# A change to a kernel

A Trainium2 kernel in Tile. Each change is traced through the code before it is run; then its result is given, and at the end why.

## The inputs

From the reference program:

~~~python
kernel_name = 'mk_adj_resnorm_d4_adj_64_5ca39a'
~~~

The reference program's inputs, by name, type and shape:

~~~text
x: float32 [8, 2048, 64]
adj: float32 [2048, 2048]
L0_gnn_embedding: float32 [2048, 16]
L0_gnn_weight: float32 [16, 3, 64, 64]
L0_gnn_bias: float32 [16, 64]
L1_gnn_H: float32 [2048, 64]
L1_gnn_W: float32 [64, 64]
L1_gnn_W_ind: float32 [64, 64]
L1_gnn_a_node: float32 [64]
L1_gnn_a_gn: float32 [64]
L1_gnn_a_ge: float32 [64]
L1_gnn_fcW: float32 [64, 128]
L1_gnn_fcb: float32 [128]
L1_gnn_av: float32 [128]
L2_gnn_weight_self: float32 [64, 64]
L2_gnn_weight_neighbor: float32 [64, 64]
L2_gnn_bias: float32 [64]
L3_gnn_W: float32 [64, 64]
~~~

## The kernel

This version passes the check below. Parts that the changes do not touch are left out, as marked.

~~~python
from contextlib import ExitStack, contextmanager
import concourse.bass as bass
from concourse import mybir
import concourse.tile as tile
from concourse.masks import make_identity
from concourse._compat import with_exitstack
F32 = mybir.dt.float32
F32R = mybir.dt.float32r
AF = mybir.ActivationFunctionType
ALU = mybir.AluOpType
AX = mybir.AxisListType
PSUM = bass.MemoryType.PSUM
DRAM = bass.MemoryType.DRAM
B, N, C, E, D, K, J = 8, 2048, 64, 64, 16, 3, 128
P = 128
NT = N // P
# ... lines 17 to 25 left out
    def __init__(self, tiles, per=1):
        self.tiles, self.per = tiles, per
# ... lines 28 to 36 left out
def kernel_body(
# ... lines 38 to 42 left out
    emb: bass.AP,
    embt: bass.AP,
    w0: bass.AP,
    bias0: bass.AP,
# ... lines 47 to 50 left out
    a_node: bass.AP,
    a_gn: bass.AP,
    a_ge: bass.AP,
    fcw: bass.AP,
    fcb: bass.AP,
    av: bass.AP,
    w2s: bass.AP,
    w2n: bass.AP,
    bias2: bass.AP,
    w3t: bass.AP,
    out: bass.AP,
):
    nc = tc.nc
    const = ctx.enter_context(tc.tile_pool(name="const", bufs=1))
    ident = const.tile([P, P], F32, tag="ident", name="ident")
    make_identity(nc, ident)
    ones = const.tile([P, P], F32, tag="ones", name="ones")
    nc.vector.memset(ones, 1.0)
    eps_t = const.tile([P, 1], F32, tag="eps", name="eps_t")
    nc.vector.memset(eps_t, EPS)
    flag = const.tile([P, 1], mybir.dt.int32, tag="flag", name="flag")
    cols_of = {
        k: const.tile([P, NT], F32, tag=k, name=k)
        for k in ("s1", "s2", "sdeg", "dinv", "dinv2", "sdinv")
    }
    def buffer(pool, k, name, per=1):
        return Tiles(
            [pool.tile([P, BC], F32, tag=f"b{k}_{t}", name=f"{name}_{t}") for t in range(NT)], per
        )
    def b_view(t2):
        return t2.rearrange("p (b c) -> p b c", b=B)
    def bcast(small):
        return small.unsqueeze(2).to_broadcast([P, B, C])
    def swapped(t2, bq):
        return t2[:, 4 * bq * C:4 * (bq + 1) * C].rearrange("p (l h c) -> p h l c", l=2, h=2)
    def layernorm(ln, r, dst, name, swap=False, mhalf=None):
        r3 = b_view(r)
        s = ln([P, B], "s", f"s_{name}")
        nc.vector.tensor_reduce(s, r3, AX.X, ALU.add)
        nc.vector.scalar_tensor_tensor(
            r3, bcast(s), -1.0 / C, r3, op0=ALU.mult, op1=ALU.add
        )
        sq = ln([P, BC], "sq", f"sq_{name}")
        nc.scalar.activation(sq, r, AF.Square, scale=C ** -0.5)
        var = ln([P, B], "var", f"var_{name}")
        nc.vector.tensor_reduce(var, b_view(sq), AX.X, ALU.add)
        rstd = ln([P, B], "rstd", f"rstd_{name}")
        if mhalf is not None:
            nc.vector.tensor_scalar(var, var, EPS, None, op0=ALU.add)
            nc.gpsimd.tensor_tensor(rstd, var, mhalf, ALU.pow)
        else:
            std = ln([P, B], "std", f"std_{name}")
            nc.scalar.activation(std, var, AF.Sqrt, bias=eps_t)
            nc.vector.reciprocal(rstd, std)
        if not swap:
            nc.vector.tensor_tensor(b_view(dst), r3, bcast(rstd), ALU.mult)
            return
        for bq in range(2):
            nc.vector.tensor_tensor(
                swapped(dst, bq),
                r[:, 4 * bq * C:4 * (bq + 1) * C].rearrange("p (h l c) -> p h l c", h=2, l=2),
                rstd[:, 4 * bq:4 * bq + 4].rearrange("p (h l o) -> p h l o", h=2, o=1)
                .to_broadcast([P, 2, 2, C]),
                ALU.mult,
            )
    def transpose(dst, src):
        nc.tensor.matmul(dst, src, ident, start=True, stop=True, is_transpose=True)
# ... lines 118 to 124 stand in the diff
        for h in range(halves):
            nc.scalar.dma_start(t[h * n:(h + 1) * n], vec.rearrange("(f o) -> f o", o=1))
        return t
    def poly_sum(ps_p, srcs, w_sb, emb_sb, j, ncols, r3):
        for bq in range(2):
            for dq in range(4):
                pp = ps_p.tile([P, 2, 2, 4 * C], F32, tag="pp", name=f"pp_{j}_{bq}_{dq}")
                for pl in range(2):
                    for k, src in enumerate(srcs):
                        for h in range(2):
                            rs = slice(h * 64, (h + 1) * 64)
                            nc.tensor.matmul(
                                pp[:, h, pl, :],
                                src[rs, 2 * bq + pl, ncols],
                                w_sb[rs, k, dq * 4 * C:(dq + 1) * 4 * C],
                                start=k == 0,
                                stop=k == K - 1,
                            )
                ppv = pp.rearrange("p h l (d o) -> p (h l) d o", d=4)
                rb = r3[:, 4 * bq:4 * bq + 4, :]
                for dd in range(4):
                    d = 4 * dq + dd
                    nc.vector.scalar_tensor_tensor(
                        rb, ppv[:, :, dd, :], emb_sb[:, j, d:d + 1], rb,
                        op0=ALU.mult, op1=ALU.add,
                    )
    @contextmanager
    def program_order():
        traced = nc.cur_bb.bb.instructions
        before = traced[-1]
        yield
        start = next(k for k in reversed(range(len(traced))) if traced[k] is before) + 1
        last = {}
        for ins in traced[start:]:
            if ins.engine in (
                mybir.EngineType.PE, mybir.EngineType.DVE, mybir.EngineType.Activation,
                mybir.EngineType.Pool,
            ):
                if ins.engine in last:
                    tc.add_manual_dep(
                        ins, last[ins.engine].name,
                        mybir.DependencyInfo(
                            mybir.DependencyClass.NoSync, mybir.DependencyReason.DATA
                        ),
                        reason="program_order",
                    )
                last[ins.engine] = ins
# ... lines 172 to 182 stand in the diff
        nc.gpsimd.dma_start(pm, hyp.rearrange("(t p) e -> p t e", p=P))
        nc.vector.tensor_scalar(pm, pm, 0.0, None, op0=ALU.is_gt)
        wa = box[0:C, NT * E:NT * E + C]
        nc.gpsimd.dma_start(wa, w1)
        an = box[0:C, NT * E + C:NT * E + 2 * C]
        nc.gpsimd.dma_start(an, a_node.partition_broadcast(C))
        avc = box[:, NT * E + 2 * C:NT * E + 2 * C + 1]
        nc.gpsimd.dma_start(avc, av.rearrange("(f o) -> f o", o=1))
        cnt = box[:, 1200:1200 + NT]
        nc.vector.tensor_reduce(cnt, pm, AX.X, ALU.add)
        part = box[:, 1300:1300 + NT + E + 3]
        nc.vector.memset(part, 0.0)
        nc.vector.tensor_scalar(part[:, 0:NT], cnt, -3.0, 0.0, op0=ALU.add, op1=ALU.max)
        nc.vector.tensor_reduce(
            part[:, NT:NT + E], pm.rearrange("p t e -> p e t"), AX.X, ALU.add
        )
        nc.vector.tensor_scalar(cnt, cnt, 1.0, None, op0=ALU.is_lt)
        nc.vector.tensor_reduce(part[:, NT + E:NT + E + 1], cnt, AX.X, ALU.add)
        nc.vector.scalar_tensor_tensor(
            part[:, NT + E + 1:NT + E + 2], avc, -1.0, avc, op0=ALU.mult, op1=ALU.max
        )
        sq = part[0:C, NT + E + 2:NT + E + 3]
        nc.vector.tensor_tensor(wa, wa, an, ALU.mult)
        nc.vector.tensor_reduce(sq, wa, AX.X, ALU.add)
        nc.vector.tensor_tensor(sq, sq, sq, ALU.mult)
        tot = tot[:, 0:NT + E + 3]
        nc.tensor.matmul(tot, ones, part, start=True, stop=True)
        good = box[:, 1400:1400 + NT + E + 3]
        for lo, hi, bound, op in (
            (0, NT, 128.5, ALU.is_lt),
            (NT, NT + E, 0.5, ALU.is_gt),
            (NT + E, NT + E + 1, 0.5, ALU.is_lt),
            (NT + E + 1, NT + E + 2, 40.0, ALU.is_lt),
            (NT + E + 2, NT + E + 3, 25.0, ALU.is_lt),
        ):
            nc.vector.tensor_scalar(good[:, lo:hi], tot[:, lo:hi], bound, None, op0=op)
        ok = const.tile([P, 1], F32, tag="ok", name="ok")
        nc.vector.tensor_reduce(ok, good, AX.X, ALU.min)
        return ok
    scr = ctx.enter_context(tc.tile_pool(name="scr", bufs=1, space=DRAM))
    masks = [scr.tile([P, NT, P], F32, tag=f"m{j}", name=f"mask_{j}") for j in range(NT)]
    kept = [scr.tile([P, BC], F32, tag=f"k{j}", name=f"kept_{j}") for j in range(NT)]
    def first_product(own, pre, rawp, mskp, y_hi, y_lo, sb):
        x_hi, x_lo = buffer(own, 0, "x_hi"), buffer(own, 1, "x_lo")
        with tc.tile_pool(name="acc0", bufs=7, space=PSUM) as ps_acc, tc.tile_pool(
            name="sm0", bufs=1, space=PSUM
        ) as ps_s:
# ... lines 230 to 236 stand in the diff
                    j = 4 * g + 2 * h + t
                    nc.scalar.copy(r_(x_hi[:, j, :]), raw[:, t, :])
                    nc.vector.tensor_tensor(
                        r_(x_lo[:, j, :]), raw[:, t, :], x_hi[:, j, :], ALU.subtract
                    )
            for q in range(NQ):
                qc = slice(q * QW, (q + 1) * QW)
                accs = [
                    ps_acc.tile([P, BC], F32, tag="acc", name=f"y1p_{4 * q + jj}")
                    for jj in range(4)
                ]
                kks = [q] + [kk for kk in range(4) if kk != q]
                dg = pre.tile([P, 4, P], F32, tag="dg", name=f"dg_{q}")
                for i, kk in enumerate(kks):
                    for h in range(2):
                        raw = rawp.tile([P, 2, QW], F32, tag="raw", name=f"raw_{q}_{kk}_{h}")
                        nc.sync.dma_start(raw, at[q, kk][:, 2 * h:2 * h + 2, :])
                        if q == 0:
                            split_x(kk, h)
                        m = mskp.tile([P, 2, QW], F32, tag="m", name=f"m_{q}_{kk}_{h}")
                        nc.vector.tensor_scalar(r_(m), raw, 0.0, None, op0=ALU.is_gt)
                        if i == 0:
                            for t in range(2):
                                jj = 2 * h + t
                                nc.vector.tensor_tensor(
                                    dg[:, jj, :], raw[:, t, jj * P:(jj + 1) * P], ident, ALU.mult
                                )
                        for t in range(2):
                            mt = 4 * kk + 2 * h + t
                            for jj in range(4):
                                for part in (x_hi, x_lo):
                                    nc.tensor.matmul(
                                        accs[jj],
                                        r_(m[:, t, jj * P:(jj + 1) * P]),
                                        r_(part[:, mt, :]),
                                        start=i + h + t == 0 and part is x_hi,
                                        stop=i == 3 and h + t == 2 and part is x_lo,
                                    )
                    if i == 0:
                        sp = ps_s.tile([P, QW], F32, tag="sp", name=f"sp_{q}")
                        nc.tensor.matmul(
                            sp, ones, dg.rearrange("p j n -> p (j n)"), start=True, stop=True
                        )
                        nc.scalar.copy(sb[:, qc], sp)
                        sp = ps_s.tile([P, QW], F32, tag="sp", name=f"sc_{q}")
                        for jj in range(4):
                            j = 4 * q + jj
                            nc.tensor.matmul(
                                sp[:, jj:jj + 1], sb[0:1, j * P:(j + 1) * P], ones[0:1, 0:1],
                                start=True, stop=True,
                            )
                        nc.vector.tensor_copy(cols_of["s1"][:, 4 * q:4 * q + 4], sp[:, 0:4])
                for jj in range(4):
                    j = 4 * q + jj
                    s = cols_of["s1"][:, j:j + 1]
                    nc.scalar.activation(r_(y_hi[:, j, :]), accs[jj], AF.Copy, scale=s)
                    nc.vector.scalar_tensor_tensor(
                        r_(y_lo[:, j, :]), accs[jj], s, y_hi[:, j, :],
                        op0=ALU.mult, op1=ALU.subtract,
                    )
                if q == 0:
                    box = pre.tile([P, 4 * QW], F32, tag="box", name="flagbox")
                    sp = ps_s.tile([P, QW], F32, tag="sp", name="flagp")
                    ok = lists_flag(box, sp)
            nc.vector.tensor_scalar(cols_of["s2"], cols_of["s1"], 2.0, None, op0=ALU.mult)
        return ok
    @with_exitstack
    def layer1(
        stack, own, fcw_sb, fcb_sb, av_sb, x1, h_sb, i_hi, i_lo, kept, mask_tile, times_mask
    ):
# ... lines 307 to 323 left out
        with tc.tile_pool(name="fa", bufs=2) as fa, tc.tile_pool(
            name="ftr", bufs=2, space=PSUM
        ) as ps_tr, tc.tile_pool(name="fmm", bufs=2, space=PSUM) as ps_mm, tc.tile_pool(
            name="fag", bufs=1, space=PSUM
        ) as ps_ag:
# ... lines 329 to 335 left out
            for i, v in enumerate((a_node, a_gn, a_ge)):
                nc.scalar.dma_start(vecs[:, i, :], v.partition_broadcast(P))
# ... lines 338 to 389 left out
            nc.tensor.matmul(
                pb[:, NT:NT + 1], fcw_sb[0:C], ones[0:C, 0:1], start=True, stop=True
# ... lines 392 to 396 left out
            nc.vector.tensor_tensor(fcg_sb, fcb_sb, pb[:, NT:NT + 1], ALU.subtract)
# ... lines 398 to 491 left out
            for h in range(2):
                rs = slice(h * 64, (h + 1) * 64)
                nc.tensor.matmul(fc[:, h, :], fcw_sb[rs], heT[rs], start=True, stop=True)
            th = fa.tile([P, 2, QW], F32, tag="the", name="the", bufs=1)
            nc.scalar.activation(th, fc, AF.Tanh, bias=fcb_sb)
            sp = ps_tr.tile([P, QW], F32, tag="tr", name="sep")
            for b in range(B):
                nc.tensor.matmul(
                    sp[:, b:b + 1], th[:, b % 2, (b // 2) * P:(b // 2 + 1) * P], av_sb,
# ... lines 501 to 541 left out
        def units(j, dst):
# ... lines 543 to 555 left out
            ST = small("ST", f"ST_{j}", (P, P), 3)
# ... lines 557 to 639 left out
            dst[j] = g
# ... lines 641 to 659 left out
        def mix_and_norm(j):
# ... lines 661 to 668 left out
            for i, src in enumerate((g, ind)):
                mv = ps_m.tile([P, BC], F32, tag="m", name=f"trm_{j}_{i}")
                for pr in range(NP):
                    pc = slice(pr * P, (pr + 1) * P)
                    transpose(mv[:, pc], src[:, pc])
# ... lines 674 to 681 left out
                for h in range(2):
                    rs = slice(h * 64, (h + 1) * 64)
                    nc.tensor.matmul(fc[:, h, :], fcw_sb[rs], sT[rs], start=True, stop=True)
                fcs.append(fc)
                yield f"fc{i}"
            nc.scalar.activation(fc, fc, AF.Tanh, bias=fcb_sb)
# ... lines 688 to 691 left out
            for b in range(B):
                nc.tensor.matmul(
                    df[:, b:b + 1], th[:, b % 2, (b // 2) * P:(b // 2 + 1) * P], av_sb,
# ... lines 695 to 725 left out
                nc.scalar.activation(x2[:, j, bc], r[:, bc], AF.Copy, scale=rstd[:, b:b + 1])
            yield "x2"
        g_of, ind_of, dlt_of = {}, {}, {}
        unit = {j: units(j, g_of) for j in range(NT)}
        mixer = {j: mix_and_norm(j) for j in range(NT)}
        product = {j: industry(j) for j in range(NT)}
        first = "sx ST gates tau"
        second = "gp0 z0 exp0 dp t3 e0 w0 gp1 z1 exp1 e1 w1"
        turns = (
            "q.ind u.gp0 u.z0 q.dlt m.xg m.tr0 f.rstd m.sT0 u.exp0 v.sx m.fc0 o.mult m.tr1 u.dp "
            "m.sT1 s.ga p.i u.t3 u.e0 o.r p.i u.w0 u.gp1 v.ST p.i m.th0 s.red o.s m.fc1 u.z1 "
            "p.i o.centre p.i p.i m.th1 u.exp1 m.sub p.i v.gates u.e1 f.x2 v.tau s.g p.i o.sq "
            "u.w1 m.df m.sw o.var"
        )
        def run(who, j, whats):
            for what in whats.split():
                if 0 <= j < NT:
                    got = next(who[j])
                    assert got == what, (j, got, what)
        with program_order():
            run(unit, 0, first)
            run(unit, 0, second)
            run(unit, 1, first)
            for t in range(NT + 3):
                now = {"p": (product, t), "q": (product, t - 1), "u": (unit, t + 1), "v": (unit, t + 2),
                       "s": (unit, t), "m": (mixer, t - 1), "o": (mixer, t - 2),
                       "f": (mixer, t - 3)}
                for turn_ in turns.split():
                    who, what = turn_.split(".")
                    run(*now[who], what)
        return x2
    def layer0(
        own, l0s, rawp, mskp, ps_acc, ps_tr, ps_p, w_sb, emb_sb, bias_sb, sb, bad, deg, y_hi, y_lo, x1
    ):
        raws, msk, terms, resid, norm = {}, {}, {}, {}, {}
        homes = {"xT": (0, 1, 2), "xs": (3, 4), "y1": (5,), "y1T": (6, 7), "r": (8, 9),
                 "y2": (10,), "y2T": (11, 12), "cs": (13, 14), "sq": (15,)}
        turn = {}
        def tile(tag, name, shape=(P, BC), bufs=2):
            if tag not in homes:
                return l0s.tile(list(shape), F32, tag=tag, name=name, bufs=bufs)
            turn[tag] = turn.get(tag, -1) + 1
            home = homes[tag][turn[tag] % len(homes[tag])]
            return own.tile(list(shape), F32, tag=f"b0_{home}", name=name)
        def load_adj(j):
            raws[j] = []
            for h in range(2):
                raw = rawp.tile([P, 8, P], F32, tag="raw", name=f"adj_{j}_{h}")
                for k in range(2):
                    nc.sync.dma_start(
                        raw[:, 4 * k:4 * k + 4, :],
                        at[j // 4, 2 * h + k][:, :, (j % 4) * P:(j % 4 + 1) * P],
                    )
                raws[j].append(raw)
        def load_x(j):
            ncols = slice(j * P, (j + 1) * P)
            xT = tile("xT", f"xT_{j}", (P, NP, P))
            nc.sync.dma_start(xT, xt[:, :, ncols])
            et = tile("et", f"et_{j}", (D, P))
            nc.sync.dma_start(et, embt[:, ncols])
            xs = tile("xs", f"xs_{j}")
            nc.sync.dma_start(xs, xn[ncols, :])
            terms[j] = {"x": xT, "et": et, "xs": xs}
        def mask(j, h):
            m = mskp.tile([P, 8, P], F32, tag="m", name=f"msk_{j}_{h}")
            nc.vector.tensor_scalar(r_(m), raws[j][h], 0.0, None, op0=ALU.is_gt)
            nc.sync.dma_start(masks[j][:, 8 * h:8 * h + 8, :], m)
# ... lines 793 to 799 stand in the diff
            cs = tile("cs", f"cs_{j}_{h}", (P, 4, P))
            nc.gpsimd.tensor_tensor(cs, m[:, 0:4], m[:, 4:8], ALU.add)
            nc.gpsimd.tensor_tensor(cs[:, 0:2], cs[:, 0:2], cs[:, 2:4], ALU.add)
            nc.gpsimd.tensor_tensor(cs[:, 0], cs[:, 0], cs[:, 1], ALU.add)
            msk[j, h, "s"] = ms, cs
        def compare(j, h):
            ms, cs = msk[j, h, "s"]
            nc.vector.scalar_tensor_tensor(
                ms, ms, 1.0, raws[j][h], op0=ALU.mult, op1=ALU.not_equal,
                accum_out=bad[:, 2 * j + h:2 * j + h + 1],
            )
        def first_terms(j):
            y1 = tile("y1", f"y1_{j}")
            nc.gpsimd.tensor_tensor(y1, y_hi[:, j, :], y_lo[:, j, :], ALU.add)
            tr = ps_tr.tile([P, NP, P], F32, tag="tr", name=f"try1_{j}")
            for pr in range(NP):
                transpose(tr[:, pr, :], y1[:, pr * P:(pr + 1) * P])
            y1T = tile("y1T", f"y1T_{j}", (P, NP, P))
            nc.scalar.copy(y1T, tr)
            terms[j]["y1"] = y1T
            bp = ps_tr.tile([P, QW], F32, tag="tr", name=f"bp_{j}")
            nc.tensor.matmul(bp[:, 0:C], terms[j]["et"], bias_sb, start=True, stop=True)
            bn = tile("bn", f"bn_{j}", (P, C))
            nc.scalar.copy(bn, bp[:, 0:C])
            r = tile("r", f"r0_{j}")
            for bq in range(2):
                nc.gpsimd.tensor_tensor(
                    r[:, 4 * bq * C:4 * (bq + 1) * C]
                    .rearrange("p (h l c) -> p h l c", h=2, l=2),
                    swapped(terms[j]["xs"], bq),
                    bn.rearrange("p (h l c) -> p h l c", h=1, l=1).to_broadcast([P, 2, 2, C]),
                    ALU.add,
                )
            resid[j] = r
        def product(j):
            acc = ps_acc.tile([P, BC], F32, tag="acc", name=f"y2p_{j}")
            for mt in range(NT):
                for part in (y_hi, y_lo):
                    nc.tensor.matmul(
                        acc, r_(msk[j, mt // 8][:, mt % 8, :]), r_(part[:, mt, :]),
                        start=mt == 0 and part is y_hi, stop=mt == NT - 1 and part is y_lo,
                    )
                if mt == NT - 1:
                    y2 = tile("y2", f"y2_{j}")
                    nc.scalar.activation(y2, acc, AF.Copy, scale=cols_of["s2"][:, j:j + 1])
                    terms[j]["y2n"] = y2
                yield
        def second_term(j):
            y2 = terms[j]["y2n"]
            tr = ps_tr.tile([P, NP, P], F32, tag="tr", name=f"try2_{j}")
            for pr in range(NP):
                transpose(tr[:, pr, :], y2[:, pr * P:(pr + 1) * P])
            y2T = tile("y2T", f"y2T_{j}", (P, NP, P))
            nc.vector.tensor_tensor(y2T, tr, terms[j]["x"], ALU.subtract)
            terms[j]["y2"] = y2T
        def degrees(j):
            cs = [msk[j, h, "s"][1] for h in range(2)]
            dp = ps_tr.tile([P, QW], F32, tag="tr", name=f"dgp_{j}")
            for h in range(2):
                nc.tensor.matmul(
                    dp[:, 0:1], cs[h][:, 0], ones[:, 0:1], start=h == 0, stop=h == 1
                )
            nc.scalar.copy(deg[:, j:j + 1], dp[:, 0:1])
        def weigh(j, g):
            bq, dq = divmod(g, 4)
            r3 = b_view(resid[j])
            pp = ps_p.tile([P, 2, 2, 4 * C], F32, tag="pp", name=f"pp_{j}_{bq}_{dq}")
            for pl in range(2):
                for k, name in enumerate(("x", "y1", "y2")):
                    for h in range(2):
                        rs = slice(h * 64, (h + 1) * 64)
                        nc.tensor.matmul(
                            pp[:, h, pl, :],
                            terms[j][name][rs, 2 * bq + pl],
                            w_sb[rs, k, dq * 4 * C:(dq + 1) * 4 * C],
                            start=k == 0,
                            stop=k == K - 1,
                        )
            ppv = pp.rearrange("p h l (d o) -> p (h l) d o", d=4)
            rb = r3[:, 4 * bq:4 * bq + 4, :]
            for dd in range(4):
                d = 4 * dq + dd
                nc.vector.scalar_tensor_tensor(
                    rb, ppv[:, :, dd, :], emb_sb[:, j, d:d + 1], rb, op0=ALU.mult, op1=ALU.add
                )
        def normed(j, step):
            r = resid[j]
            if step == 0:
                s = tile("s", f"s_l0_{j}", (P, B))
                nc.vector.tensor_reduce(s, b_view(r), AX.X, ALU.add)
                nc.vector.scalar_tensor_tensor(
                    b_view(r), bcast(s), -1.0 / C, b_view(r), op0=ALU.mult, op1=ALU.add
                )
                sq = tile("sq", f"sq_l0_{j}")
                nc.scalar.activation(sq, r, AF.Square, scale=C ** -0.5)
                norm[j] = sq
            elif step == 1:
                var = tile("var", f"var_l0_{j}", (P, B))
                nc.vector.tensor_reduce(var, b_view(norm[j]), AX.X, ALU.add)
                std = tile("std", f"std_l0_{j}", (P, B))
                nc.scalar.activation(std, var, AF.Sqrt, bias=eps_t)
                norm[j] = std
            else:
                rstd = tile("rstd", f"rstd_l0_{j}", (P, B))
                nc.vector.reciprocal(rstd, norm[j])
                for bq in range(2):
                    nc.vector.tensor_tensor(
                        swapped(x1[:, j, :], bq),
                        r[:, 4 * bq * C:4 * (bq + 1) * C]
                        .rearrange("p (h l c) -> p h l c", h=2, l=2),
                        rstd[:, 4 * bq:4 * bq + 4].rearrange("p (h l o) -> p h l o", h=2, o=1)
                        .to_broadcast([P, 2, 2, C]),
                        ALU.mult,
                    )
                nc.sync.dma_start(kept[j], x1[:, j, :])
        def when(j, f, *args):
            if 0 <= j < NT:
                f(j, *args)
        load_adj(0)
        load_x(0)
        load_adj(1)
        load_x(1)
        for j in range(2):
            for h in range(2):
# ... lines 924 to 974 stand in the diff
            a = pool.tile([P, NT, P], F32, tag="mj", name=f"mj_{name}_{j}")
            nc.sync.dma_start(a, masks[j])
            return a
        def times_mask(acc, a, hi, lo, mt):
            for part in (hi, lo):
                nc.tensor.matmul(
                    acc, r_(a[:, mt, :]), r_(part[:, mt, :]),
                    start=mt == 0 and part is hi, stop=mt == NT - 1 and part is lo,
                )
        def ln_tiles(pool):
            return lambda shape, tag, name: pool.tile(shape, F32, tag=tag, name=name)
        own = top.enter_context(tc.tile_pool(name="own", bufs=1))
# ... lines 987 to 1002 stand in the diff
            ) as ps_acc, tc.tile_pool(name="trs0", bufs=2, space=PSUM) as ps_tr, tc.tile_pool(
                name="pps0", bufs=2, space=PSUM
            ) as ps_p:
                layer0(
                    own, l0s, rawp, mskp, ps_acc, ps_tr, ps_p, w_sb, emb_sb, bias_sb, sb, bad, deg,
                    y_hi, y_lo, x1,
                )
                s1, dinv = cols_of["s1"], cols_of["dinv"]
                nc.vector.tensor_tensor(deg, deg, s1, ALU.mult)
                nc.vector.tensor_scalar(deg, deg, 0.0, None, op0=ALU.max)
                nc.scalar.activation(dinv, deg, AF.Sqrt, bias=ones[:, 0:1])
                nc.vector.reciprocal(dinv, dinv)
                nc.vector.tensor_tensor(cols_of["dinv2"], dinv, dinv, ALU.mult)
                nc.vector.tensor_tensor(cols_of["sdinv"], s1, dinv, ALU.mult)
                nc.vector.tensor_scalar(deg, deg, 1.0, None, op0=ALU.max)
                nc.vector.reciprocal(deg, deg)
                nc.vector.tensor_tensor(cols_of["sdeg"], s1, deg, ALU.mult)
                nc.vector.tensor_reduce(bad[:, 0:1], bad, AX.X, ALU.add)
                sp = ps_tr.tile([P, QW], F32, tag="tr", name="badp")
                nc.tensor.matmul(sp[:, 0:1], ones, bad[:, 0:1], start=True, stop=True)
                nc.vector.tensor_scalar(bad[:, 0:1], sp[:, 0:1], 0.5, None, op0=ALU.is_lt)
                nc.vector.tensor_tensor(bad[:, 0:1], bad[:, 0:1], ok, ALU.mult)
                nc.vector.tensor_scalar(flag, bad[:, 0:1], -1.0, 1.0, op0=ALU.mult, op1=ALU.add)
        h_sb = buffer(own, 0, "h")
        x2 = layer1(
            own, fcw_sb, fcb_sb, av_sb, x1, h_sb, y_hi, y_lo, kept, mask_tile, times_mask
        )
        with tc.tile_pool(name="l2", bufs=2) as l2p, tc.tile_pool(
            name="mj2", bufs=3
        ) as mjp, tc.tile_pool(name="ylo", bufs=1) as ylop, tc.tile_pool(
            name="acc2", bufs=2, space=PSUM
        ) as ps_acc, tc.tile_pool(name="tr2", bufs=2, space=PSUM) as ps_tr, tc.tile_pool(
            name="mm2", bufs=2, space=PSUM
        ) as ps_mm:
            ln = ln_tiles(l2p)
            def x_transposed(x, j, name):
                tr = ps_tr.tile([P, NP, P], F32, tag="tr", name=f"tr_{name}")
                for pr in range(NP):
                    transpose(tr[:, pr, :], x[:, j, pr * P:(pr + 1) * P])
                xT = l2p.tile([P, NP, P], F32, tag="xT", name=f"xT_{name}")
                nc.vector.tensor_copy(xT, tr)
                return xT
            u_hi, u_lo = y_hi, y_lo
            for j in range(NT):
                xT = x_transposed(x2, j, f"l2_{j}")
                for p2 in range(2):
                    mm = ps_mm.tile([P, 2, 2, P], F32, tag="mm", name=f"u_{j}_{p2}")
                    for i in range(2):
                        nc.tensor.matmul(
                            mm[:, i], xT[:, 2 * p2 + i, :], w2_sb, start=True, stop=True
                        )
                    cs = slice(p2 * 256, (p2 + 1) * 256)
                    def pair(t):
                        return t[:, j, cs].rearrange("p (i c) -> p i c", i=2)
                    nc.scalar.copy(r_(pair(u_hi)), mm[:, :, 1, :])
                    nc.vector.tensor_tensor(
                        r_(pair(u_lo)), mm[:, :, 1, :], pair(u_hi), ALU.subtract
                    )
                    nc.vector.tensor_tensor(pair(x2), mm[:, :, 0, :], pair(x2), ALU.add)
                nc.gpsimd.tensor_tensor(
                    b_view(x2[:, j, :]), b_view(x2[:, j, :]),
                    bias2_sb.unsqueeze(1).to_broadcast([P, B, C]), ALU.add,
                )
            v_hi = buffer(own, 1, "v_hi")
            v_lo = buffer(ylop, 0, "v_lo")
            def projected(j):
                xT = x_transposed(x2, j, f"l3_{j}")
                mm = ps_mm.tile([P, BC], F32, tag="mm", name=f"yp_{j}")
                for pr in range(NP):
                    nc.tensor.matmul(
                        mm[:, pr * P:(pr + 1) * P], xT[:, pr, :], w3_sb, start=True, stop=True
# ... lines 1074 to 1108 left out
    def general_program(ctx):
# ... lines 1110 to 1124 left out
        def a_loader(pool):
            held = {}
            def piece(q, kk):
                if (q, kk) not in held:
                    if len(held) == AT_BUFS:
                        del held[next(iter(held))]
                    t = pool.tile([P, 4, QW], F32, tag="at", name=f"at_{q}_{kk}")
# ... lines 1132 to 1144 left out
        with tc.tile_pool(name="gl0", bufs=1) as l0, tc.tile_pool(
            name="gat0", bufs=AT_BUFS
        ) as at0, tc.tile_pool(name="gacc0", bufs=2, space=PSUM) as ps_acc, tc.tile_pool(
            name="gtr0", bufs=2, space=PSUM
        ) as ps_tr, tc.tile_pool(name="gpp0", bufs=2, space=PSUM) as ps_p:
            piece = a_loader(at0)
            w_sb, emb_sb, bias_sb = load_w0(l0)
            y1 = buffer(l0, 0, "y1")
# ... lines 1153 to 1173 left out
            for q in reversed(range(NQ)):
                cols = slice(q * QW, (q + 1) * QW)
                xT = l0.tile([P, NP, QW], F32, tag="xT", name=f"xT_{q}")
                nc.scalar.dma_start(xT, xt[:, :, cols])
                y1T = l0.tile([P, NP, QW], F32, tag="y1T", name=f"y1T_{q}")
                y2T = l0.tile([P, NP, QW], F32, tag="y2T", name=f"y2T_{q}")
# ... lines 1180 to 1197 left out
                for jj in range(4):
                    j = 4 * q + jj
                    ncols = slice(jj * P, (jj + 1) * P)
                    et = lnp.tile([D, P], F32, tag="et", name=f"get_{j}")
                    nc.scalar.dma_start(et, embt[:, j * P:(j + 1) * P])
                    bp = ps_tr.tile([P, QW], F32, tag="tr", name=f"bp_{j}")
                    nc.tensor.matmul(
                        bp[:, 0:C], et, bias_sb, start=True, stop=True
# ... lines 1206 to 1218 left out
                    poly_sum(ps_p, (xT, y1T, y2T), w_sb, emb_sb, j, ncols, r3)
# ... lines 1220 to 1223 left out
        wts = ctx.enter_context(tc.tile_pool(name="gwts", bufs=1))
        def replicated(vec, name):
            col = column(vec, 2, name + "_c", wts)
            t = wts.tile([P, P], F32, tag=name, name=name)
# ... lines 1228 to 1232 left out
        w1_sb = wts.tile([P, 2, P], F32, tag="w1", name="w1_sb")
        block_diag(w1_sb[:, 0, :], w1)
        block_diag(w1_sb[:, 1, :], w1i)
        anode_sb = replicated(a_node, "anode")
        agn_sb = replicated(a_gn, "agn")
        age_sb = wts.tile([P, C], F32, tag="age", name="age_sb")
        nc.scalar.dma_start(age_sb, a_ge.partition_broadcast(P))
        fcw_sb = wts.tile([P, J], F32, tag="fcw", name="fcw_sb")
        for h in range(2):
            nc.scalar.dma_start(fcw_sb[h * 64:(h + 1) * 64], fcw)
        fcb_sb = column(fcb, 1, "fcb", wts)
        av_sb = column(av, 1, "av", wts)
        av_mix = wts.tile([P, 2, 2, P], F32, tag="avmix", name="av_mix")
        nc.gpsimd.memset(av_mix, 0.0)
        for h in range(2):
            s = slice(h * 64, (h + 1) * 64)
            nc.vector.tensor_copy(av_mix[:, 0, h, s], av_sb.to_broadcast([P, 64]))
            nc.vector.tensor_scalar(
                av_mix[:, 1, h, s], av_sb.to_broadcast([P, 64]), -1.0, None, op0=ALU.mult
            )
        summer = wts.tile([P, 63 + P], F32, tag="summer", name="summer")
# ... lines 1254 to 1256 left out
        w2_sb = wts.tile([P, 2, P], F32, tag="w2", name="w2_sb")
        block_diag(w2_sb[:, 0, :], w2s)
        block_diag(w2_sb[:, 1, :], w2n)
        bias2_sb = wts.tile([1, 1, C], F32, tag="bias2", name="bias2_sb")
        nc.scalar.dma_start(bias2_sb, bias2.rearrange("(a b c) -> a b c", a=1, b=1))
        w3_sb = wts.tile([P, P], F32, tag="w3", name="w3_sb")
        block_diag(w3_sb, w3t)
# ... lines 1264 to 1269 left out
        with tc.tile_pool(name="g_h", bufs=1) as hp:
# ... lines 1271 to 1277 left out
            with tc.tile_pool(name="g_l1b", bufs=1) as l1b, tc.tile_pool(
                name="g_l1s", bufs=2
            ) as l1s, tc.tile_pool(name="g_trb", bufs=2, space=PSUM) as ps_tr, tc.tile_pool(
                name="g_mmb", bufs=4, space=PSUM
            ) as ps_mm, tc.tile_pool(name="g_aggb", bufs=1, space=PSUM) as ps_agg:
# ... lines 1283 to 1366 left out
                nc.tensor.matmul(
                    mm, fcw_sb[0:C], heT.rearrange("f r e -> f (r e)"), start=True, stop=True
                )
                te = l1b.tile([P, BC], F32, tag="xa", name="te")
                nc.scalar.activation(te, mm, AF.Tanh, bias=fcb_sb)
                avr = l1s.tile([P, P], F32, tag="avr", name="avr", bufs=1)
                nc.vector.tensor_copy(avr, av_sb.to_broadcast([P, P]))
# ... lines 1374 to 1377 left out
            with tc.tile_pool(name="g_l1c", bufs=2) as l1c, tc.tile_pool(
                name="g_l1t", bufs=2
            ) as l1t, tc.tile_pool(name="g_l1z", bufs=2) as l1z, tc.tile_pool(
                name="g_trc", bufs=2, space=PSUM
            ) as ps_tr, tc.tile_pool(name="g_hb", bufs=2, space=PSUM) as ps_hb, tc.tile_pool(
# ... lines 1383 to 1474 left out
        with tc.tile_pool(name="g_l1e", bufs=2) as l1e, tc.tile_pool(
            name="g_acce", bufs=2, space=PSUM
        ) as ps_acc, tc.tile_pool(name="g_fce", bufs=2, space=PSUM) as ps_fc, tc.tile_pool(
            name="g_dfe", bufs=2, space=PSUM
        ) as ps_df, tc.tile_pool(name="g_tre", bufs=2, space=PSUM) as ps_tr:
            for q in range(NQ):
# ... lines 1481 to 1487 left out
                for pr in range(NP):
# ... lines 1489 to 1501 left out
                    for n, (h, s) in enumerate((h, s) for h in range(2) for s in range(2)):
                        rs = slice(h * 64, (h + 1) * 64)
                        fc = ps_fc.tile([P, QW], F32, tag="fc", name=f"fc_{q}_{pr}_{n}")
                        nc.tensor.matmul(fc, fcw_sb[rs], (ind, g)[s][rs], start=True, stop=True)
                        th = l1e.tile([P, QW], F32, tag="th", name=f"th_{q}_{pr}_{n}")
                        nc.scalar.activation(th, fc, AF.Tanh, bias=fcb_sb)
# ... lines 1508 to 1532 left out
        with tc.tile_pool(name="g_l2", bufs=1) as l2p, tc.tile_pool(
            name="g_acc2", bufs=2, space=PSUM
        ) as ps_acc, tc.tile_pool(name="g_tr2", bufs=2, space=PSUM) as ps_tr, tc.tile_pool(
            name="g_mm2", bufs=4, space=PSUM
        ) as ps_mm:
# ... lines 1538 to 1545 left out
            for j in reversed(range(NT)):
                xT = x_transposed(j, f"l2_{j}")
                us = ps_mm.tile([P, BC], F32, tag="mm", name=f"us_{j}")
                nc.tensor.matmul(
                    us, ones[0:1, :], bias2_sb.to_broadcast([1, B, C]), start=True, stop=False
                )
                for pr in range(NP):
                    nc.tensor.matmul(
                        us[:, pr * P:(pr + 1) * P], xT[:, pr, :], w2_sb[:, 0, :],
# ... lines 1555 to 1557 left out
                for pr in range(NP):
                    nc.tensor.matmul(
                        un[:, pr * P:(pr + 1) * P], xT[:, pr, :], w2_sb[:, 1, :], start=True, stop=True
# ... lines 1561 to 1572 left out
            for j in range(NT):
                xT = x_transposed(j, f"l3_{j}")
                yp = ps_mm.tile([P, BC], F32, tag="mm", name=f"yp_{j}")
                for pr in range(NP):
                    nc.tensor.matmul(
                        yp[:, pr * P:(pr + 1) * P], xT[:, pr, :], w3_sb, start=True, stop=True
# ... lines 1579 to 1598 left out
    needed = nc.values_load(
        flag[0:1, 0:1], min_val=0, max_val=1,
        skip_runtime_bounds_check_because="written as 0 or 1 above",
    )
# ... lines 1603 to 1605 left out
def kernel(**inputs):
# ... lines 1607 to 1612 left out
    laid = {
# ... lines 1614 to 1616 left out
        "emb": g["L0_gnn_embedding"],
        "embt": g["L0_gnn_embedding"].T,
        "w0": g["L0_gnn_weight"].transpose(2, 1, 0, 3).reshape(C, K, D * C),
        "bias0": g["L0_gnn_bias"],
# ... lines 1621 to 1627 left out
        "fcw": g["L1_gnn_fcW"],
        "fcb": g["L1_gnn_fcb"],
        "av": g["L1_gnn_av"],
        "w2s": g["L2_gnn_weight_self"],
        "w2n": g["L2_gnn_weight_neighbor"],
        "bias2": g["L2_gnn_bias"],
        "w3t": g["L3_gnn_W"].T,
# ... lines 1635 to 1642 left out
    args.append(nc.dram_tensor("out_0", (N, BC), F32, kind="ExternalOutput").ap())
# ... lines 1644 to 1647 left out
~~~

## The check

Each version is built for the chip and then run in the instruction-level simulator with its race detector on. The run must end, and the outputs must be finite and agree with the reference within bounds. A version can fail by a data race, a semaphore race, a deadlock, NaN or inf, wrong values, a read of memory that it has not written, or a refusal by the build. The simulator fills memory that was never written with NaN and refuses most reads of bytes that still belong to an earlier tile. Tile gives a tile its slot at its first write; tiles of one tag take their slots in the order in which the code first writes them, while other ready work may be reordered; a deadlock over slots is found when the kernel is built. The race detector takes semaphore waits and drains, with what follows from them, as order. Queue order serves between TensorE's matmuls and transposes, except in the row-tile case below; on another engine it does not order a compute instruction's write after an earlier compute instruction's read, whatever the distance. It also counts as data races, when nothing orders them, two engines on one PSUM bank and 32-partition quadrant, reads included; two matmuls from different row tiles of one tiling mode into one bank and quadrant; and two Pool instructions in which different Q7 cores both read or both write the same 16 partitions, the cores being counted from each operand's start partition. A wait on an engine's compute instruction covers its earlier compute instructions. Most reads of SBUF or PSUM bytes last written under another tensor's name are refused, padding included.

## Change 1, to the kernel above

~~~diff
--- before.py
+++ after.py
@@ -118,7 +118,7 @@
     def block_diag(dst, src):
         nc.gpsimd.memset(dst, 0.0)
         for h in range(2):
-            nc.scalar.dma_start(dst[h * 64:(h + 1) * 64, h * 64:(h + 1) * 64], src)
+            nc.sync.dma_start(dst[h * 64:(h + 1) * 64, h * 64:(h + 1) * 64], src)
     def column(vec, halves, name, pool):
         n = vec.shape[0]
         t = pool.tile([P, 1], F32, tag=name, name=name)
@@ -172,11 +172,11 @@
     def load_w0(pool):
         w_sb = pool.tile([P, K, D * C], F32, tag="w", name="w0_sb")
         for h in range(2):
-            nc.scalar.dma_start(w_sb[h * 64:(h + 1) * 64], w0)
+            nc.sync.dma_start(w_sb[h * 64:(h + 1) * 64], w0)
         emb_sb = pool.tile([P, NT, D], F32, tag="emb", name="emb_sb")
-        nc.scalar.dma_start(emb_sb, emb.rearrange("(t p) d -> p t d", p=P))
+        nc.sync.dma_start(emb_sb, emb.rearrange("(t p) d -> p t d", p=P))
         bias_sb = pool.tile([D, C], F32, tag="bias", name="bias0_sb")
-        nc.scalar.dma_start(bias_sb, bias0)
+        nc.sync.dma_start(bias_sb, bias0)
         return w_sb, emb_sb, bias_sb
     def lists_flag(box, tot):
         pm = box[:, 0:NT * E].rearrange("p (t e) -> p t e", e=E)
@@ -230,7 +230,7 @@
             def split_x(g, h):
                 raw = rawp.tile([P, 2, QW], F32, tag="raw", name=f"xraw_{g}_{h}")
                 lo = g * QW + h * 2 * P
-                nc.scalar.dma_start(
+                nc.sync.dma_start(
                     raw, xn[lo:lo + 2 * P, :].rearrange("(t p) c -> p t c", p=P)
                 )
                 for t in range(2):
@@ -793,7 +793,7 @@
             msk[j, h] = m
         def scaled(j, h):
             m = msk[j, h]
-            ms = tile("ms", f"ms_{j}_{h}", (P, 8, P), 1)
+            ms = tile("ms", f"ms_{j}_{h}", (P, 8, P))
             nc.gpsimd.tensor_tensor(
                 ms, m, sb[:, j * P:(j + 1) * P].unsqueeze(1).to_broadcast([P, 8, P]), ALU.mult
             )
@@ -924,51 +924,63 @@
                 mask(j, h)
         with program_order():
             first_terms(0)
+            scaled(0, 0)
+            scaled(0, 1)
             for _ in product(0):
                 pass
             second_term(0)
-            for j in range(2):
-                for h in range(2):
-                    scaled(j, h)
-                    compare(j, h)
-                degrees(j)
             for j in range(NT + 1):
-                it = product(j + 1) if j + 1 < NT else iter(())
-                when(j + 2, load_adj)
+                first = j == 0
+                if not first:
+                    when(j + 2, load_adj)
                 when(j + 2, load_x)
                 for g in range(8):
                     when(j, weigh, g)
-                    for _ in range((3, 3, 3, 3, 3, 1, 0, 0)[g]):
-                        next(it, None)
                     if g == 0:
                         when(j - 1, normed, 0)
-                        when(j + 1, first_terms)
+                        if first:
+                            compare(0, 0)
+                            compare(0, 1)
+                            load_adj(2)
                     elif g == 1:
                         when(j - 1, normed, 1)
+                        if first:
+                            degrees(0)
+                        when(j + 1, scaled, 0)
                     elif g == 2:
                         when(j - 1, normed, 2)
+                        when(j + 1, first_terms)
+                    elif g == 3:
+                        if j + 1 < NT:
+                            for _ in product(j + 1):
+                                pass
+                        when(j + 1, compare, 0)
+                        when(j + 1, scaled, 1)
                         when(j + 2, mask, 0)
-                    elif g == 3:
                         when(j + 2, mask, 1)
-                        when(j + 2, scaled, 0)
                     elif g == 5:
-                        when(j + 2, compare, 0)
-                        when(j + 2, scaled, 1)
+                        when(j + 1, compare, 1)
                     elif g == 6:
                         when(j + 1, second_term)
                     elif g == 7:
-                        when(j + 2, compare, 1)
-                        when(j + 2, degrees)
+                        when(j + 1, degrees)
     def short_program(top):
         wts = top.enter_context(tc.tile_pool(name="wts", bufs=1))
         fcw_sb = wts.tile([P, J], F32, tag="fcw", name="fcw_sb")
-        for h in range(2):
-            nc.scalar.dma_start(fcw_sb[h * 64:(h + 1) * 64], fcw)
-        fcb_sb = column(fcb, 1, "fcb", wts)
-        av_sb = column(av, 1, "av", wts)
+        fcb_sb = wts.tile([P, 1], F32, tag="fcb", name="fcb_sb")
+        av_sb = wts.tile([P, 1], F32, tag="av", name="av_sb")
         w2_sb = wts.tile([P, 2, P], F32, tag="w2", name="w2_sb")
         bias2_sb = wts.tile([P, C], F32, tag="bias2", name="bias2_sb")
         w3_sb = wts.tile([P, P], F32, tag="w3", name="w3_sb")
+        def load_weights():
+            for h in range(2):
+                nc.sync.dma_start(fcw_sb[h * 64:(h + 1) * 64], fcw)
+            for t, vec in ((fcb_sb, fcb), (av_sb, av)):
+                nc.sync.dma_start(t, vec.rearrange("(f o) -> f o", o=1))
+            block_diag(w2_sb[:, 0, :], w2s)
+            block_diag(w2_sb[:, 1, :], w2n)
+            nc.sync.dma_start(bias2_sb, bias2.partition_broadcast(P))
+            block_diag(w3_sb, w3t)
         big = top.enter_context(tc.tile_pool(name="big", bufs=1))
         y_hi, y_lo = buffer(big, 0, "y_hi"), buffer(big, 1, "y_lo")
         def mask_tile(pool, j, name):
@@ -987,16 +999,13 @@
         with tc.tile_pool(name="l0", bufs=1) as l0, tc.tile_pool(
             name="raw", bufs=4
         ) as rawp, tc.tile_pool(name="msk", bufs=4) as mskp:
-            w_sb, emb_sb, bias_sb = load_w0(l0)
-            block_diag(w2_sb[:, 0, :], w2s)
-            block_diag(w2_sb[:, 1, :], w2n)
-            nc.scalar.dma_start(bias2_sb, bias2.partition_broadcast(P))
-            block_diag(w3_sb, w3t)
             sb = l0.tile([P, N], F32, tag="sb", name="sb")
             bad = l0.tile([P, 2 * NT], F32, tag="bad", name="bad")
             deg = l0.tile([P, NT], F32, tag="deg", name="deg")
             with tc.tile_pool(name="pre", bufs=1) as pre:
                 ok = first_product(own, pre, rawp, mskp, y_hi, y_lo, sb)
+            w_sb, emb_sb, bias_sb = load_w0(l0)
+            load_weights()
             x1 = buffer(own, 1, "x1")
             with tc.tile_pool(name="l0s", bufs=2) as l0s, tc.tile_pool(
                 name="accs0", bufs=2, space=PSUM
~~~

### Trace

1. The diff, hunk by hunk.
- `block_diag`: its two DMAs move from the scalar to the sync queue; destinations are w2, w3 and the general program's block weights.
- `load_w0`: w, emb and bias0 loads move to sync.
- `split_x`: the `xraw` load (tag "raw", 4 slots) moves to sync.
- `scaled`: tag "ms" goes from 1 to 2 slots of 4 KiB.
- `layer0` main loop: new order of `scaled`, `compare`, `degrees`, `first_terms`, `product`, `mask`, `load_adj`; the product is no longer interleaved.
- `short_program`: fcb and av become bare tiles; `load_weights` collects the loads.
- Loads of w0 and the other weights move behind `first_product`.

2. Are the moved DMAs legal? All are plain F32 copies without transpose, cast or accumulate. The Trainium skill's DMA page ties cast and accumulate to GpSimd and gives plain copies to SP or ACT, so SP may issue all of these. Destination patterns are unchanged: `dst[h*64:(h+1)*64, ...]`, `[P, 1]` from `"(f o) -> f o"`, and a broadcast source. `xraw` keeps `"(t p) c -> p t c"`.

3. Who writes the moved weights before the first read? w_sb, emb_sb and bias_sb are returned by `load_w0(l0)` before `layer0(...)`; the first readers are `first_terms(0)` (bias) and `weigh(0, 0)`. `first_product` takes `y_hi, y_lo, sb` and no weights. fcw, fcb, av, w2, bias2 and w3 are all written by `load_weights()` before `layer0`, hence before `layer1` and layer 2. The two halves of fcw cover 128 partitions. fcb and av have J = 128 values, filling `[P, 1]`, as `column` did with one half. `block_diag` memsets the whole block on Pool, then two DMAs write disjoint diagonal blocks; Tile tracks that write after write. The names `fcb_sb` and `av_sb` now label the same tiles for writer and reader.

4. Can l0 get tiles after "pre" has opened and closed? `const.tile(... tag="ok")` in `lists_flag` is likewise a late tile in an outer pool, so the printed code relies on this construct. The w tile is new in its tag and needs no earlier tile released.

5. Space, since ms grows by 4 KiB. big: 2 × 16 × 2048 = 65536. own: 65536. wts: 512+32+32+1024+256+512 = 2368. const: about 1504. l0: 12288+1024+256+8192+128+64 = 21952. raw and msk: 4 × 4096 each, 32768. l0s: et 1024, ms 8192, bn 512, four small tags 256, together 9984. Sum 199648 bytes against about 208 KiB. There are about 13 KiB spare, and "pre" (10240) is closed before l0s opens. Some const lines might be unseen, but the margin is comfortable.

6. `split_x` on sync: could the raw slots form a cycle? First trip order: `raw_0_0_0`, `xraw_0_0`, `raw_0_0_1`, `xraw_0_1`: four slots. The fifth load waits for one of these four, such as `raw_0_0_0`, whose readers (the mask and two dg products) come earlier in the code. The sixth waits likewise, for instance on `xraw_0_0`, read by the copy and the subtract. Every wait points backwards, so a single SP queue does not close a circle.

7. The loop: does each first write come after the last access of the tile that held the slot? Start: raw holds adj_0_0, adj_0_1, adj_1_0, adj_1_1; "m" holds the four masks. Then `first_terms(0)`, `scaled(0,0)` (ms slot A, cs home 13), `scaled(0,1)` (ms slot B, cs home 14), the whole of `product(0)`, `second_term(0)`. With the old single ms slot, two `scaled` before any `compare` would make Pool wait for `compare(0,0)`; two slots hold both.

8. Trip j=0. `load_x(2)`: xT home 2, et slot of et_0, xs home 3, the latter two last read in `first_terms(0)`. g=0: `compare(0,0)`, `compare(0,1)`, then `load_adj(2)` taking adj_0's two slots, whose last readers are exactly those compares. That is the reason for the `first` case, and the order holds. g=1: `degrees(0)` reads cs homes 13 and 14, then `scaled(1,0)` takes ms A (freed by `compare(0,0)`) and home 13 (freed by `degrees(0)`). g=2: `first_terms(1)`: homes 5, 7, 9. g=3: `product(1)`, y2 home 10, whose predecessor was read in `second_term(0)`; `compare(1,0)`; `scaled(1,1)` takes ms B and home 14; `mask(2,0)` and `mask(2,1)` take msk_0's slots, whose readers (product(0), scaled(0,*), the store) are earlier, and raws[2] was loaded at g=0. g=5 `compare(1,1)`, g=6 `second_term(1)`, g=7 `degrees(1)`.

9. Trip j=1. `load_adj(3)` takes adj_1's slots, last read at j=0, g=3 and g=5. `load_x(3)`: xT home 0, last read by `weigh(0,7)`; et_1 and xs_1 were used up in `first_terms(1)`. g=0 `normed(0,0)`; g=1 `normed(0,1)`, `scaled(2,0)`: ms A freed by `compare(1,0)`, home 13 by `degrees(1)`. g=2: `normed(0,2)` precedes `first_terms(2)`, which needs r home 8. Is r0_0 finished? Its last reader is `normed(0,2)`, just before; had the two been swapped, DVE and Pool would circle. y1T home 6 was last read by `weigh(0,7)`. g=3: msk_3 takes msk_1's slots; `product(1)` and `scaled(1,1)` came before. g=6: y2T home 11, last read by `weigh(0,7)`. A middle trip j=7 repeats this with tiles 6, 7, 8 and 9.

10. Last trips. j=14: `scaled`, `compare`, `product`, `degrees` on 15; mask(16) is skipped. j=15: only weigh and `normed(14)`. j=16: `normed(15, 0..2)`. compare covers 0 by the special case and 1..15 by j+1, so all 32 columns of bad are written; deg likewise 16 columns; masks 0..15 all reach DRAM; load_adj covers 0, 1, 2, then 3..15.

11. PSUM. acc 2 banks, tr 2, pp 2 × 2 banks: eight, unchanged. `pp[:, h]` puts each row tile in its own 2 KiB bank. A product is one chain in its own acc bank, so running it whole leaves the start and stop flags intact. `dgp` takes tr slots whose predecessors are evacuated earlier in code.

12. Does program_order add an edge against data? It chains PE, DVE, Activation and Pool in trace order, and steps 7–10 show that trace order respects every data and slot dependency. SP is not chained, and its loads wait only on earlier work.

13. Race question: ms has a Pool write, then an in-place DVE compare, then a Pool rewrite; the slot release carries a wait on DVE. cs: Pool writes, PE reads, Pool rewrites after a PE wait; PE's wait on Pool covers earlier Pool reads. The Pool operands in `layer0` all start at partition 0, so each Q7 core stays on its own partitions.

14. Weighing. No certain fault appears, and the arithmetic is the same sums in the same order per tile. The riskiest new access is `load_adj(2)` into adj_0's slots, closed by `compare(0, 1)` just before it; next is ms's second slot, closed by the `ms` tile line. Left-out const lines are the small residue. The forecast is that the version passes.

Verdict before the run: it passes the check (chance of passing: 90 in 100).

### Result

The version passed the check. It also gave the right result on a Trainium2 chip.

## Why change 1 passed

A near version deadlocked:

~~~text
DeadlockException: Deadlock detected!
Tile xT_3_1426 (needed by I-1427, InstDMACopy from kernel.py::783) is waiting for a slot of tag 'b0_0' of pool 'own' (bufs=1); all of that tag's slots are held by xT_0_1084.
Tile xT_4_1670 (needed by I-1671, InstDMACopy from kernel.py::783) is waiting for a slot of tag 'b0_1' of pool 'own' (bufs=1); all of that tag's slots are held by xT_1_1096.
Tile xT_5_1914 (needed by I-1915, InstDMACopy from kernel.py::783) is waiting for a slot of tag 'b0_2' of pool 'own' (bufs=1); all of that tag's slots are held by xT_2_1184.
[cut]
~~~

From that version to this one:

~~~diff
--- before.py
+++ after.py
@@ -945,4 +945,6 @@
                     elif g == 1:
                         when(j - 1, normed, 1)
+                        if first:
+                            degrees(0)
                         when(j + 1, scaled, 0)
                     elif g == 2:
@@ -962,6 +964,4 @@
                         when(j + 1, second_term)
                     elif g == 7:
-                        if first:
-                            degrees(0)
                         when(j + 1, degrees)
     def short_program(top):
~~~

The deciding place is tag "cs", whose homes (13, 14) hold only the two halves of one j. `scaled(1, 0)` must write home 13, held by `cs_0_0`, whose last reader is the matmul in `degrees(0)`. This version traces `degrees(0)` at g == 1, just before `when(j + 1, scaled, 0)`, so that reader is ahead.

In the near version `degrees(0)` stood at g == 7. Pool would wait in `scaled(1, 0)` for that PE matmul. `program_order()` chains Pool, so the y1 add of `first_terms(1)` at g == 2 waits behind it; the PE transposes of that y1 wait for the add; and PE is chained too, so `degrees(0)` waits behind those transposes. The circle closes.

The printed lines name `xT_3`, `xT_4` and `xT_5` waiting for 'b0_0', 'b0_1' and 'b0_2'. These are likely consequences: `xT_0` is released only after `weigh(0, 7)`, stuck behind the same PE instructions. The message is cut, and its printed part does not name the cs pair.

Before the change `degrees(j)` closed each j of the opening loop, so `degrees(0)` came before the `scaled` calls of j = 1. The deciding rule, from the code and the stated slot rule: on chained engines, the last reader of a held slot must not depend on the write that awaits the slot.

The trace in hindsight. Step 8 decided it: "home 13 (freed by `degrees(0)`)", with `degrees(0)` ahead of `scaled(1,0)`. That order is what the near version lacks, though step 14 ranked `load_adj(2)` and the ms slots as riskier.

Step 9 is false in "had the two been swapped, DVE and Pool would circle": `first_terms` has no DVE instruction, so DVE could reach `normed(0, 2)` and free r home 8 while Pool waited. That swap was not run in this version, but the kernel before the change traces `first_terms(j + 1)` at g == 0, ahead of `normed(j - 1, 2)` at g == 2, and it passes.

The pass settles the space doubt that step 5 left to unseen const lines.

To carry over. When instructions are reordered under forced per-engine program order, check for every reused slot that the last reader of the old tile is traced before the new tile's first write, or at least does not sit behind it, on the same engine's chain or through another engine's, the special first trip included.
